# A change to a kernel

A Trainium2 kernel in raw Bass. Each change is traced through the code before it is run; then its result is given, and at the end why.

## The inputs

From the reference program:

~~~python
kernel_name = 'mk_gnn_ffn_d1_gnn_r8_95a2b8'
~~~

The reference program's inputs, by name, type and shape:

~~~text
x: float32 [12500, 256]
src: int32 [200000]
dst: int32 [200000]
edge_weight: float32 [200000]
L0_gnn_eps: float32 [1]
L0_gnn_W1: float32 [256, 256]
L0_gnn_b1: float32 [256]
L0_gnn_g1: float32 [256]
L0_gnn_be1: float32 [256]
L0_gnn_W2: float32 [256, 256]
L0_gnn_b2: float32 [256]
L0_gnn_g2: float32 [256]
L0_gnn_be2: float32 [256]
L0_ffn_W1: float32 [256, 1024]
L0_ffn_b1: float32 [1024]
L0_ffn_Wg: float32 [1024, 8]
L0_ffn_bg: float32 [8]
L0_ffn_Wd: float32 [8, 1024, 256]
L0_ffn_bd: float32 [8, 256]
~~~

## The kernel

This version passes the check below. Parts that the changes do not touch are left out, as marked.

~~~python
from contextlib import ExitStack
import concourse.bass as bass
from concourse import mybir
F32 = mybir.dt.float32
F32R = mybir.dt.float32r
F16 = mybir.dt.float16
BF16 = mybir.dt.bfloat16
I32 = mybir.dt.int32
ALU = mybir.AluOpType
ACT = mybir.ActivationFunctionType
AX = mybir.AxisListType
P = 128
N = 12500
E = 200000
D = 256
DH = D // P
HID = 1024
KC = HID // P
NE = 8
EPS = 1e-5
CH = 4
CN = CH * P
NCH = -(-N // CN)
NPAD = NCH * CN
LAST = NCH - 1
GT = 14
T2 = GT // 2
GE = GT * P
NG = -(-E // GE)
GLAST = E - (NG - 1) * GE
NBK = -(-N // P)
NB = NBK + 1
RUN = 4
QS = 4
RUNS = QS * P
QJ = QS * RUN
VALS = 5
SORTED = VALS * QJ
BATCH = 28
NBATCH = NG // BATCH
PITCH = 256
ROW = D + 4
ROW_ID = D
ROW_W = D + 1
PIECE = RUN * ROW
MAXRUNS = NG * RUNS
CAPR = 608
CROWS = CAPR * RUN
CJ = CROWS // P
# ... lines 50 to 56 stand in the diff
NOWHERE = PAIRS_E * CAP
STRAY = NOWHERE + P
REGION_ROWS = STRAY + CN
PAY_X = HID
PAY_GATE = HID + D
PAY_TOKEN = PAY_GATE + NE
PAY = PAY_TOKEN + 4
NO_TOKEN = 1 << 20
TTILES = N // P + NE
TURN_LOGITS_AT = 1
COUNT_AT = 3
XN_AT = 5
def ds(start, size):
    return bass.ds(start, size)
class Steps:
    def __init__(self, eng, sem):
        self.eng, self.sem = eng, sem
        self.restart()
    def restart(self):
        self.eng.sem_clear(self.sem)
        self.n = 0
    def link(self, ins):
        self.n += 1
        ins.then_inc(self.sem, 1)
        self.eng.wait_ge(self.sem, self.n)
ROOT_GUESS = float(0x5F3759DF)
class Memory:
    def __init__(self, nc, ctx, phase):
        self.nc, self.ctx, self.phase = nc, ctx, phase
    def sb(self, name, shape, dt=F32):
        return self.ctx.enter_context(self.nc.sbuf_tensor(f"{self.phase}_{name}", shape, dt))
    def ps(self, name, shape, dt=F32):
        return self.ctx.enter_context(self.nc.psum_tensor(f"{self.phase}_{name}", shape, dt))
# ... lines 90 to 96 left out
        self.after = m.sb("after", [P, P], BF16)
# ... lines 98 to 103 left out
        self.steps = m.sem("steps")
# ... lines 105 to 143 left out
class Edges:
    def __init__(self, m):
        self.of_bucket = m.sb("of_bucket", [P, NB, 2], BF16)
        self.of_row = m.sb("of_row", [P, P], BF16)
        self.of_run = m.sb("of_run", [P, RUNS], F16)
        self.run = m.sb("run", [P, QS])
# ... lines 150 to 155 left out
        self.only = m.sb("only", [P, BATCH - 1 + P], BF16)
        self.spread = m.sb("spread", [P, BATCH, P], F16)
        self.far = m.sb("far", [P, 1])
# ... lines 159 to 164 left out
        self.first = m.sb("first", [NB, NG])
# ... lines 166 to 168 left out
def sort_edges(nc, c, k, x, src, dst, weight, gnn_eps, plain):
    with ExitStack() as ctx:
# ... lines 171 to 173 left out
        total_x = m.sb("total_x", [P, 2, CH, 1])
        mean = m.sb("mean", [P, 2, CH, 1])
        squares = m.sb("squares", [P, 2, CH, 1])
        eps = m.sb("eps", [P, 1])
        std = m.sb("std", [P, 2, CH, 1])
        rstd = m.sb("rstd", [P, 2, CH, 1])
        lift = m.sb("lift", [P, 2, CH, 1])
        eps_in = m.sb("eps_in", [P, 1])
        hot = m.sb("hot", [P, BATCH, T2, NB, 2], BF16)
        least = m.sb("least", [NG, 1])
        most = m.sb("most", [NG, 1])
        strange = m.sb("strange", [NG, 1])
        ramp = m.sb("ramp", [P, P], I32)
        line = m.sb("line", [P, P], I32)
        down = m.sb("down", [P, 1], I32)
        rev = m.sb("rev", [P, NE], I32)
        of_bucket = m.sb("of_bucket", [P, NB, 2], I32)
        of_run = m.sb("of_run", [P, RUNS], I32)
        run = m.sb("run", [P, QS], I32)
        only = m.sb("only", [P, BATCH - 1 + P], I32)
        equal = m.sb("equal", [P, P])
        tiles = m.sb("tiles", [BATCH, T2, NB, 2])
        pairs = m.sb("pairs", [BATCH, T2, NB])
        upto = m.sb("upto", [BATCH, T2 + 1, NB])
        offset = m.sb("offset", [P, T2, NB, 2], F16)
        need_i = m.sb("need_i", [BATCH, NB], I32)
        need = m.sb("need", [BATCH, NB])
        base = m.sb("base", [BATCH, NB])
        place = m.sb("place", [P, BATCH, GT])
        where = m.sb("where", [P, BATCH, GT], I32)
        part = m.sb("part", [P, BATCH, GT], I32)
        runs = m.sb("runs", [NB, NG])
        runsT = m.sb("runsT", [NG, NB])
        earlier = m.sb("earlier", [NB, NG])
        total = m.sb("total", [NB, 1])
        start = m.sb("start", [NB, 1])
        at = m.sb("at", [NB, NG])
        moved = m.sb("moved", [NB, NG])
        moves = m.sb("moves", [NB, NG, 4], BF16)
        widest = m.sb("widest", [NB, 1])
        edge = m.sb("edge", [NB, NG])
        bad = m.sb("bad", [NB, 1])
        reached = m.sb("reached", [NB, 2, RUNS], BF16)
        dest = m.sb("dest", [P, NG, QS])
        raised = m.sb("raised", [P, 1])
        banks = m.ps("banks", [P, 2, 8, PITCH])
        ranks, counts = banks[:, 0], banks[:, 1]
        turned = banks.rearrange("p s (b h) f -> p s b (h f)", h=2)
        wide = counts.rearrange("p b f -> p (b f)").rearrange("p (g c) -> p g c", c=16)
        quarters = wide[:, 0:NG, :].rearrange("p g (q v) -> p g q v", v=4)
        raw = hot[:].rearrange("p g a b u -> p (g a b u)")
        nsrc, ndst, nw, nbits, nf = (raw[0:NG, 2 * GE * n:2 * GE * (n + 1)].bitcast(dt)
                                     for n, dt in enumerate((I32, I32, F32, I32, F32)))
        flat = raw[0:NG, 10 * GE:16 * GE].rearrange("p (a e) -> p a e", a=1 + VALS)
        spread = raw[:, 16 * GE:16 * GE + 2 * BATCH * P].bitcast(I32).rearrange("p (a m) -> p a m", a=BATCH)
        x_in = [m.sem(f"x_in{s}") for s in range(2)]
        edge_in = m.sem("edge_in")
        bases_in = m.sem("bases_in")
        eps_sem = m.sem("eps_in")
        pads_set = m.sem("pads_set")
        slot_set = m.sem("slot_set")
        iotas = m.sem("iotas")
        consts = m.sem("consts")
        eps_set = m.sem("eps_set")
        total_ready = m.sem("total_ready")
        mean_ready = m.sem("mean_ready")
        squares_ready = m.sem("squares_ready")
        std_ready = m.sem("std_ready")
        norm_ready = m.sem("norm_ready")
        xn_ready = m.sem("xn_ready")
        stored = [m.sem(f"stored{s}") for s in range(2)]
        flat_ready = m.sem("flat_ready")
        col_done = m.sem("col_done")
        col_kept = m.sem("col_kept")
        hot_ready = m.sem("hot_ready")
        counted = m.sem("counted")
# ... lines 250 to 269 left out
        with nc.Block() as block:
            @block.sync
            def _(sp):
                full = (NG - 1) * GE
                for to, a in ((nsrc, src), (ndst, dst), (nw, weight)):
                    sp.dma_start(to[0:MOST, :], a[0:MOST * GE].rearrange("(g e) -> g e", e=GE)).then_inc(edge_in, 16)
                sp.wait_ge(pads_set, 2)
                for to, a in ((nsrc, src), (ndst, dst), (nw, weight)):
                    sp.dma_start(to[MOST:NG - 1, :], a[MOST * GE:full].rearrange("(g e) -> g e", e=GE)).then_inc(edge_in, 16)
                    sp.dma_start(to[NG - 1:NG, 0:GLAST], a[full:E].rearrange("(o e) -> o e", o=1)).then_inc(edge_in, 16)
                sp.dma_start(ndst[NG - 1:NG, GLAST:GE],
                             dst[E - (GE - GLAST):E].rearrange("(o e) -> o e", o=1)).then_inc(edge_in, 16)
# ... lines 282 to 288 left out
                with nc.allow_non_contiguous_dma("the first target of each group"):
                    sp.dma_start(k.bases[0:1, 0:NG - 1],
                                 dst[0:full].rearrange("(o g e) -> o g e", o=1, e=GE)[:, :, 0]).then_inc(bases_in, 16)
# ... lines 292 to 311 left out
            def _(pool):
# ... lines 313 to 317 left out
                pool.iota(of_run[:], [[1, RUNS]], base=0, channel_multiplier=0).then_inc(iotas, 1)
# ... lines 319 to 326 left out
            def _(act):
# ... lines 328 to 364 left out
                turn(1, 1, 0)
                with act.Fori(1, LAST // 2, 1) as i:
                    turn(2 * i, 0, i)
                    turn(2 * i + 1, 1, i)
                turn(LAST, 0, LAST // 2)
                def reach(i, s):
                    if later(i, 2):
                        act.wait_ge(placed, i - 1)
                    act.activation(reached[:, s, :], k.of_run[0:NB, :], ACT.Sign, bias=edge[:, i:i + 1]).then_inc(reached_ready, 1)
                act.wait_ge(asked, 6)
                for n in range(NG):
                    reach(n, n % 2)
            @block.vector
            def _(dve):
                steps = Steps(dve, steps_sem)
                dve.wait_ge(iotas, 8)
                dve.tensor_scalar(c.ident[:], ramp[:], 0.0, None, ALU.is_equal)
                dve.tensor_scalar(k.ident16[:], ramp[:], 0.0, None, ALU.is_equal).then_inc(consts, 1)
                dve.tensor_scalar(c.after[:], ramp[:], 0.0, None, ALU.is_gt)
                dve.tensor_scalar(k.below[:], ramp[:], 0.0, None, ALU.is_gt)
                dve.tensor_copy(c.line[:], line[:])
                dve.tensor_copy(k.down[:], down[:])
                dve.tensor_copy(c.rev[:], rev[:])
                dve.memset(eps[:], EPS).then_inc(eps_set, 1)
                dve.memset(c.ones16[:], 1.0)
                dve.memset(k.ones[:], 1.0)
                dve.memset(upto[:, 0, :], 0.0)
                steps.link(dve.memset(offset[:], 0.0))
                dve.tensor_copy(k.of_bucket[:], of_bucket[:])
                dve.tensor_copy(k.of_row[:], line[:])
                dve.tensor_copy(k.of_run[:], of_run[:])
                dve.tensor_copy(k.run[:], run[:])
                steps.link(dve.tensor_scalar(k.far[:], down[:], float(NBK), FAR, ALU.is_equal, ALU.mult))
                dve.tensor_scalar(k.only[:], only[:], 0.0, None, ALU.is_equal)
                steps.link(dve.tensor_scalar(equal[:], ramp[:], 1.0, None, ALU.is_equal))
                steps.link(dve.tensor_tensor(k.change[:], c.ident[:], equal[:], ALU.subtract))
                steps.link(dve.tensor_scalar(k.change[:], k.change[:], 0.5, None, ALU.mult))
                dve.scalar_tensor_tensor(k.change[:, 0:1], k.far[:], 0.5 / FAR, k.change[:, 0:1], ALU.mult, ALU.add)
                steps.link(dve.tensor_scalar(equal[:], c.ident[:], SCALE, None, ALU.mult))
                steps.link(dve.tensor_tensor(k.rank[:], equal[:], k.below[:], ALU.add))
                dve.wait_ge(edge_in, 16 * 10)
                steps.restart()
                steps.link(dve.tensor_scalar(nbits, nsrc, 7, None, ALU.arith_shift_right))
                dve.tensor_copy(flat[:, 0], nbits).then_inc(flat_ready, 1)
                steps.link(dve.tensor_scalar(nsrc, nsrc, P - 1, None, ALU.bitwise_and))
                steps.link(dve.tensor_copy(nf, ndst))
                dve.tensor_copy(flat[:, 2], nsrc)
                steps.link(dve.tensor_copy(least[:], nf[:, 0:1]))
                steps.link(dve.tensor_scalar(nf, nf, least[:, 0:1], None, ALU.subtract))
                dve.tensor_copy(flat[:, 1], nf).then_inc(flat_ready, 2)
                steps.link(dve.tensor_copy(flat[:, 3], nw))
                dve.sem_inc(flat_ready, 1)
                dve.tensor_reduce(most[:], nf, AX.X, ALU.max)
                steps.link(dve.tensor_reduce(least[:], nf, AX.X, ALU.min))
                steps.link(dve.tensor_tensor(nw, nw, flat[:, 3], ALU.subtract))
                steps.link(dve.tensor_copy(flat[:, 4], nw))
                dve.sem_inc(flat_ready, 1)
                steps.link(dve.tensor_tensor(nw, nw, flat[:, 4], ALU.subtract))
                steps.link(dve.tensor_copy(flat[:, 5], nw))
                dve.sem_inc(flat_ready, 1)
                dve.wait_ge(iotas, 9)
                dve.tensor_scalar(k.spread[:], spread, 0.0, None, ALU.is_equal)
                steps.link(dve.tensor_scalar(most[:], most[:], float(P - 1), None, ALU.is_gt))
                steps.link(dve.scalar_tensor_tensor(strange[:], least[:], 0.0, most[:], ALU.is_lt, ALU.add))
                def means(i, s):
                    steps.restart()
                    if i == LAST:
                        dve.wait_ge(xn_ready, LAST - 1)
                        dve.memset(xt[:, 0], 0.0).then_inc(slot_set, 1)
                    dve.wait_ge(total_ready, i + 1)
                    dve.tensor_scalar(mean[:, s], total_x[:, s], -1.0 / D, None, ALU.mult).then_inc(mean_ready, 1)
                def scales(i, s):
                    dve.wait_ge(std_ready, i + 1)
# ... lines 438 to 440 left out
                    dve.tensor_tensor(lift[:, s], mean[:, s], rstd[:, s], ALU.mult).then_inc(norm_ready, 1)
# ... lines 442 to 452 left out
                def offsets(b):
                    steps.restart()
                    mine = slice(b * BATCH, (b + 1) * BATCH)
                    dve.wait_ge(counted, (b + 1) * BATCH)
                    steps.link(dve.tensor_copy(tiles[:].rearrange("g a b u -> g a (b u)"), counts[0:BATCH, 0:T2, 0:2 * NB]))
                    steps.link(dve.tensor_tensor(pairs[:], tiles[:, :, :, 0], tiles[:, :, :, 1], ALU.add))
                    for a in range(T2):
                        steps.link(dve.tensor_tensor(upto[:, a + 1, :], upto[:, a, :], pairs[:, a, :], ALU.add))
                    steps.link(dve.tensor_scalar(need_i[:], upto[:, T2, :], float(RUN - 1), None, ALU.add))
                    steps.link(dve.tensor_scalar(need_i[:], need_i[:], 2, None, ALU.arith_shift_right))
                    dve.tensor_copy(need[:], need_i[:]).then_inc(need_ready, 1)
                    dve.wait_ge(need_turned, b + 1)
                    dve.tensor_copy(runs[:, mine], ranks[0:NB, 0, 0:BATCH]).then_inc(runs_ready, 1)
                    dve.wait_ge(first_done, b + 1)
                    dve.tensor_copy(k.first[:, mine], ranks[0:NB, 4, 0:BATCH])
                    steps.link(dve.tensor_scalar(base[:], ranks[0:BATCH, 2, 0:NB], float(RUN), 1.0 - SCALE, ALU.mult, ALU.add))
                    steps.link(dve.tensor_tensor(pairs[:], upto[:, 0:T2, :], base[:].unsqueeze(1).to_broadcast([BATCH, T2, NB]), ALU.add))
                    dve.tensor_copy(offset[0:BATCH, :, :, 0], pairs[:])
                    dve.tensor_tensor(offset[0:BATCH, :, :, 1], pairs[:], tiles[:, :, :, 0], ALU.add).then_inc(offset_ready, 1)
                def highest(n):
                    for h, (a0, a1) in enumerate(HALVES):
                        dve.wait_ge(ranked, 2 * n + h + 1)
                        dve.tensor_reduce(place[:, n % BATCH, 2 * a0:2 * a1].rearrange("p (a u) -> p a u", u=2),
                                          ranks[:, a0:a1, 0:2 * NB].rearrange("p a (b u) -> p a u b", u=2)[:, :, :, 0:NBK],
                                          AX.X, ALU.max).then_inc(reduced, 1)
                def slots(b):
                    steps.restart()
                    mine = slice(b * BATCH, (b + 1) * BATCH)
                    dve.wait_ge(reduced, 2 * (b + 1) * BATCH)
                    steps.link(dve.tensor_scalar(where[:], place[:], 0.0, -1.0, ALU.max, ALU.add))
                    steps.link(dve.tensor_scalar(part[:], where[:], 2, P - 1, ALU.arith_shift_right, ALU.bitwise_and))
                    twice = [P, BATCH, GT, 2]
                    steps.link(dve.tensor_copy(k.row[:, mine], part[:].unsqueeze(3).to_broadcast(twice)))
                    steps.link(dve.tensor_scalar(part[:], where[:], 9, 2, ALU.arith_shift_right, ALU.logical_shift_left))
                    steps.link(dve.tensor_scalar(where[:], where[:], RUN - 1, None, ALU.bitwise_and))
                    steps.link(dve.tensor_tensor(part[:], part[:], where[:], ALU.bitwise_or))
                    steps.link(dve.tensor_copy(k.slot[:, mine], part[:].unsqueeze(3).to_broadcast(twice)))
                def totals():
                    steps.restart()
                    steps.link(dve.tensor_scalar(edge[:], k.first[:], -1.0, 0.5, ALU.mult, ALU.add))
                    dve.sem_inc(asked, 1)
                    dve.wait_ge(answered, 1)
                    dve.sem_inc(dve_turn, 1)
                    dve.tensor_copy(runsT[:], ranks[0:NG, 2, 0:NB]).then_inc(asked, 1)
                    dve.wait_ge(answered, 2)
                    dve.sem_inc(dve_turn, 1)
                    steps.link(dve.tensor_copy(earlier[:], ranks[0:NB, 4, 0:NG]))
                    steps.link(dve.tensor_tensor(total[:], earlier[:, NG - 1:NG], runs[:, NG - 1:NG], ALU.add))
                    dve.sem_inc(asked, 1)
                    dve.wait_ge(answered, 3)
                    dve.sem_inc(dve_turn, 1)
                    steps.link(dve.tensor_tensor(start[:], ranks[0:NB, 0, 0:1], k.far[0:NB, :], ALU.add))
                    dve.tensor_scalar(c.starts[:], ranks[0:1, 2, 0:NB], float(MAXRUNS), float(RUN), ALU.min, ALU.mult)
                    dve.scalar_tensor_tensor(at[:], earlier[:], start[:, 0:1], k.first[:], ALU.add, ALU.subtract).then_inc(asked, 1)
                    dve.wait_ge(answered, 4)
                    dve.sem_inc(dve_turn, 1)
                    steps.link(dve.tensor_copy(moved[:], ranks[0:NB, 4, 0:NG]))
                    for v in range(3):
                        steps.link(dve.tensor_copy(moves[:, :, v], moved[:]))
                        if v < 2:
                            steps.link(dve.tensor_tensor(moved[:], moved[:], moves[:, :, v], ALU.subtract))
                    steps.link(dve.memset(moves[:, :, 3], 0.5))
                    steps.link(dve.tensor_reduce(widest[:], k.first[:], AX.X, ALU.max))
                    steps.link(dve.tensor_scalar(bad[:], widest[:], float(RUNS), None, ALU.is_gt))
                    steps.link(dve.scalar_tensor_tensor(bad[:], total[:], float(CAPR), bad[:], ALU.is_gt, ALU.add))
                    dve.sem_inc(asked, 1)
                    dve.wait_ge(answered, 5)
                    dve.sem_inc(dve_turn, 1)
                    steps.link(dve.tensor_scalar(raised[:], ranks[:, 0, 0:1], 0.0, None, ALU.is_gt))
                    dve.tensor_copy(c.flag[:], raised[:])
                    dve.sem_inc(asked, 1)
                dve.wait_ge(col_done, COLS)
                dve.wait_ge(col_kept, 1)
                for n in range(BATCH):
                    buckets(n)
                for b in range(NBATCH):
                    offsets(b)
                    if b == NBATCH - 1:
                        totals()
                    for n in range(b * BATCH, (b + 1) * BATCH):
                        highest(n)
                        if n + BATCH < NG:
                            buckets(n + BATCH)
                    slots(b)
                dve.wait_ge(placed, NG)
                dve.sem_inc(dve_turn, 1)
                steps.link(dve.tensor_reduce(dest[:], quarters[:, :, :, 0:3], AX.X, ALU.add))
                dve.tensor_tensor(k.dest[:], dest[:], k.run[:].unsqueeze(1).to_broadcast([P, NG, QS]), ALU.add)
                dve.tensor_scalar(k.run_node[:], quarters[:, :, :, 3], NB / 2 - 1.0, float(P), ALU.add, ALU.mult)
                dve.wait_ge(eps_sem, 16)
                dve.tensor_scalar(c.eps1[:], eps_in[:], 1.0, None, ALU.add)
            @block.tensor
            def _(pe):
                pe.wait_ge(consts, 1)
                for a in range(COLS):
                    pe.wait_ge(flat_ready, a + 1)
                    if a >= 2:
                        pe.wait_ge(col_kept, a - 1)
                    for t in range(GT):
                        ins = pe.matmul(turned[:, a % 2, t // 4, t % 4 * NG:(t % 4 + 1) * NG],
                                        flat[:, a, t * P:(t + 1) * P], k.ident16[0:NG, 0:NG], start=True, stop=True)
                    ins.then_inc(col_done, 1)
# ... lines 555 to 565 left out
                def needs(b):
# ... lines 567 to 570 left out
                    pe.matmul(ranks[0:BATCH, 2, 0:NB], runs[:, mine], k.below[0:NB, 0:NB], start=True, stop=True)
                    pe.matmul(ranks[0:NB, 4, 0:BATCH], k.below[0:NB, 0:NB], runs[:, mine], start=True, stop=True).then_inc(first_done, 1)
# ... lines 573 to 585 left out
                def totals():
                    below = k.below[0:NB, 0:NB]
                    pe.wait_ge(asked, 1)
                    pe.matmul(ranks[0:NG, 2, 0:NB], runs[:], c.ident[0:NB, 0:NB], start=True, stop=True).then_inc(answered, 1)
# ... lines 590 to 592 left out
                    pe.matmul(ranks[0:NB, 0, 0:1], below, total[:], start=True, stop=True)
                    pe.matmul(ranks[0:1, 2, 0:NB], total[:], below, start=True, stop=True).then_inc(answered, 1)
# ... lines 595 to 597 left out
                    pe.matmul(ranks[:, 0, 0:1], k.ones[0:NB, :], bad[:], start=True, stop=False)
# ... lines 599 to 623 left out
def send_messages(nc, c, k, plain, messages):
    SLOTS = 4
    with ExitStack() as ctx:
# ... lines 627 to 636 left out
        msg = m.sb("msg", [P, SLOTS, QS, RUN, ROW])
        to = m.sb("to", [P, SLOTS, QS], I32)
        zeros = m.sb("zeros", [P, ROW])
        ps_found = m.ps("ps_found", [P, 512])
        ps_turned = m.ps("ps_turned", [P, 512])
        ps_local = m.ps("ps_local", [P, 2, RUN, P])
        ps_msg = m.ps("ps_msg", [P, 2, RUN, D])
# ... lines 644 to 669 left out
        runs_out = messages.rearrange("(r a) f -> r (a f)", a=RUN)
# ... lines 671 to 673 left out
            with eng.Fori(1, TURNS - 1, 1) as i:
                for u in range(SLOTS):
                    group(SLOTS * i + u, u, i)
            for u in range(SLOTS):
                group(NG - SLOTS + u, u, TURNS - 1)
        def comes(i, by):
            return not isinstance(i, int) or i + by < NG
        with nc.Block() as block:
            @block.sync
            def _(sp):
                def group(i, s, turn):
                    base = sp.value_load(k.bases[0:1, ds(i, 1)], min_val=0, max_val=N - 1)
                    if later(i, SLOTS):
                        sp.wait_ge(rest_ready, i - SLOTS + 1)
                    sp.dma_start(window[:, s, :], plain[ds(base, P), :]).then_inc(window_in[s], 16)
                sp.wait_ge(zero_set, 1)
                end = sp.value_load(c.starts[0:1, NBK:NB], min_val=0, max_val=MAXRUNS * RUN)
                sp.dma_start(messages[ds(end, CROWS), :].rearrange("(p j) f -> p j f", p=P),
                             zeros[:].unsqueeze(1).to_broadcast([P, CJ, ROW])).then_inc(zero_out, 16)
                all_groups(sp, group)
                sp.wait_ge(zero_out, 16)
            @block.gpsimd
            def _(pool):
                pool.memset(localT[:], 0.0).then_inc(localT_clear, 1)
                pool.memset(zeros[:], 0.0).then_inc(zero_set, 1)
                for s in range(SLOTS):
                    pool.memset(msg[:, s, :, :, ROW_W + 1:ROW], 0.0).then_inc(pads_set, 1)
                pool.wait_ge(pads_set, SLOTS)
                def group(i, s, turn):
                    pool.wait_ge(meta_ready, i + 1)
                    for q in range(QS):
                        pool.wait_ge(kept, QS * i + q + 1)
                        pool.sem_inc(pool_turn, 1)
# ... lines 707 to 713 stand in the diff
                    pool.wait_ge(sent[s], 16 * QS * TURNS)
            @block.vector
            def _(dve):
                steps = Steps(dve, steps_sem)
                def pairs(t):
                    return t.rearrange("p t (m u) -> p t m u", u=2)
                def rows_of(i, d):
                    if later(i, 2):
                        dve.wait_ge(sorted_, i - 1)
                    wide = [P, GT, P // 2, 2]
                    dve.tensor_tensor(pairs(in_row[:, d]), k.row[:, ds(i, 1), :, :].rearrange("p o t u -> p (o t) u").unsqueeze(2).to_broadcast(wide),
                                      k.of_row[:].rearrange("p (m u) -> p m u", u=2).unsqueeze(1).to_broadcast(wide),
                                      ALU.is_equal).then_inc(in_row_ready, 1)
                def slots_of(i, d):
                    once = [P, GT, QJ // 2, 2]
                    wide = [P, GT, VALS, QJ // 2, 2]
                    if later(i, 1):
                        dve.wait_ge(of_slot_ready, i)
                    steps.link(dve.tensor_tensor(
                        pairs(in_slot[:]), k.slot[:, ds(i, 1), :, :].rearrange("p o t u -> p (o t) u").unsqueeze(2).to_broadcast(once),
                        k.of_row[:, 0:QJ].rearrange("p (m u) -> p m u", u=2).unsqueeze(1).to_broadcast(once), ALU.is_equal))
                    if later(i, 2):
                        dve.wait_ge(sorted_, i - 1)
                    dve.tensor_tensor(
                        of_slot[:, d].rearrange("p t v (j u) -> p t v j u", u=2), pairs(in_slot[:]).unsqueeze(2).to_broadcast(wide),
                        k.vals[:, ds(i, 1), :, :, :].rearrange("p o t v u -> p (o t) v u").unsqueeze(3).to_broadcast(wide),
                        ALU.mult).then_inc(of_slot_ready, 1)
                def picks(i, q):
                    if later(i, 1):
                        dve.wait_ge(gathered, QS * (i - 1) + q + 1)
                    dve.wait_ge(cast_done, QS * i + q + 1)
                    dve.sem_inc(dve_turn, 1)
                    dve.tensor_scalar(pick[:, q * RUN:(q + 1) * RUN, :], ps_local[:, q % 2], k.down[:, 0:1], None,
                                      ALU.is_equal).then_inc(pick_ready, 1)
                def meta(i, s, d, turn):
# ... lines 749 to 755 left out
                    dve.tensor_tensor(msg[:, s, :, :, ROW_ID], found[:, d, 1, :].rearrange("p (q a) -> p q a", a=RUN),
                                      k.run_node[:, ds(i, 1), :].rearrange("p o q -> p (o q)").unsqueeze(2).to_broadcast([P, QS, RUN]),
# ... lines 758 to 762 left out
                def group(i, s, turn):
                    steps.restart()
                    near, far = (s + 1) % SLOTS, (s + 2) % SLOTS
# ... lines 766 to 776 left out
                    if comes(i, 2):
                        meta(i + 2, far, far % 2, turn if s + 2 < SLOTS else turn + 1)
# ... lines 779 to 794 left out
            def _(pe):
# ... lines 796 to 810 left out
                def cast(i, d, q):
# ... lines 812 to 815 left out
                    for a in range(RUN):
                        ins = pe.matmul(ps_local[:, q % 2, a, :], k.spread[:, q * RUN + a, :], localT[:, d, :], start=True, stop=True)
                    ins.then_inc(cast_done, 1)
                def gather(i, s, q):
# ... lines 820 to 824 left out
                    for a in range(RUN):
                        for part in range(2):
                            ins = pe.matmul(ps_msg[:, q % 2, a, :], pick[:, q * RUN + a, :], parts[:, s % 2, part, :],
# ... lines 828 to 898 left out
def collect(nc, c, layers, src, dst, weight, plain, messages, hid):
    with ExitStack() as ctx:
        m = Memory(nc, ctx, "coll")
        rows = m.sb("rows", [P, CH, CA, ROW])
        rows2 = m.sb("rows2", [P, 2, CJ - CA, ROW])
# ... lines 904 to 943 left out
        def all_buckets(eng, bucket):
# ... lines 945 to 949 left out
            for u in range(NBK - LAST * CH):
                bucket(LAST * CH + u, u, LAST)
        def buckets_in_turn(eng, bucket):
# ... lines 953 to 955 left out
            for u in range(NBK - LAST * CH):
                bucket(LAST * CH + u, u, LAST)
        def chunks_in_turn(eng, chunk):
            with eng.Fori(0, NG - 1, 1) as g:
                chunk(g * GE, False)
            chunk(E - GE, True)
# ... lines 962 to 971 left out
        def own_sum(dve, s, first):
            return dve.scalar_tensor_tensor(sums[:, s, :], own[:, s, :], c.eps1[:, 0:1], first, ALU.mult, ALU.add)
# ... lines 974 to 979 left out
        with nc.Block() as block:
            @block.sync
            def _(sp):
                general = sp.value_load(c.flag[0:1, 0:1], min_val=0, max_val=1)
                def bucket(b, u, i):
                    s = u % 2
                    at = sp.value_load(c.starts[0:1, ds(b, 1)], min_val=0, max_val=MAXRUNS * RUN)
                    mine = messages[ds(at, CROWS), :].rearrange("(p j) f -> p j f", p=P)
# ... lines 988 to 996 left out
                def slow_bucket(b, u, i):
                    def chunk(e, final):
                        sp.wait_ge(chunk_free, 1)
                        sp.sem_clear(chunk_free)
                        for to, a in ((src_col, src), (dst_col, dst), (w_col, weight)):
                            with nc.allow_non_contiguous_dma("edges in columns"):
                                sp.dma_start(to[:], a[ds(e, GE)].rearrange("(t p) -> p t", p=P)).then_inc(chunk_in, 16)
# ... lines 1004 to 1031 left out
            def _(dve):
                general = dve.value_load(c.flag[0:1, 0:1], min_val=0, max_val=1)
                steps = Steps(dve, steps_sem)
                dve.memset(hid[:, LAST, :, (NBK - LAST * CH) * P:CN], 0.0)
                steps.link(dve.tensor_scalar(nodes[:], c.line[:], float(-P), None, ALU.add))
# ... lines 1037 to 1045 left out
                def bucket(b, u, i):
# ... lines 1047 to 1050 left out
                    steps.link(dve.tensor_scalar(nodes[:], nodes[:], float(P), None, ALU.add))
                    for h, (j0, j1) in enumerate(HALVES):
# ... lines 1053 to 1060 left out
                        for j in range(max(j0, CX), j1):
                            ins = dve.tensor_scalar(hot_of(s, j), nodes[:], node_of(u, j),
                                                    weight_of(u, j), ALU.is_equal, ALU.mult)
                        ins.then_inc(hot_ready, 1)
                        if h == 0:
                            dve.wait_ge(high_ready, b + 1)
                            dve.sem_inc(dve_turn, 1)
                            for j in range(CX):
                                ins = dve.scalar_tensor_tensor(features(u, j).bitcast(F32R), features(u, j), weight_of(u, j),
                                                               high[:, s, j, :].bitcast(F32), ALU.mult, ALU.subtract)
# ... lines 1071 to 1073 left out
                def slow_bucket(b, u, i):
                    steps.restart()
                    dve.memset(acc, 0.0)
                    steps.link(dve.tensor_scalar(nodes[:], nodes[:], float(P), None, ALU.add))
                    def chunk(e, final):
# ... lines 1079 to 1082 left out
                        if final:
                            full, over = divmod(GE - GLAST, P)
# ... lines 1085 to 1088 left out
                        for t in range(GT):
                            ins = dve.tensor_scalar(hot[:, t, :], nodes[:], source[:, t:t + 1], w_col[:, t:t + 1],
                                                    ALU.is_equal, ALU.mult)
# ... lines 1092 to 1101 left out
                with dve.Else():
                    all_buckets(dve, bucket)
                    finish(NBK - 1, (NBK - 1) % 2, (NBK - 1) // 2 + 1)
            @block.tensor
            def _(pe):
# ... lines 1107 to 1146 left out
                with pe.Else():
                    all_buckets(pe, bucket)
                    turn(NBK - 1, (NBK - 1) % 2)
            @block.scalar
            def _(act):
# ... lines 1152 to 1173 left out
                with act.Else():
                    all_buckets(act, bucket)
                    keep(NBK - 1, LAST, (NBK - 1) % CH)
def linear(nc, c, layers, gating, hid, scale, shift):
    with ExitStack() as ctx:
# ... lines 1179 to 1217 left out
        with nc.Block() as block:
# ... lines 1219 to 1236 left out
            def _(dve):
# ... lines 1238 to 1245 left out
                def affine(a, sc, sh, base):
# ... lines 1247 to 1255 left out
                    steps.link(dve.tensor_tensor(sc[:], tmp[:], vec[:, a, 1, :], ALU.mult))
                    steps.link(dve.tensor_tensor(tmp[:], mv[:, :, 0], sc[:], ALU.mult))
# ... lines 1258 to 1370 left out
def gate(nc, c, layers, gating, x, wd, hid, expert_w, scale, shift, regions, ends, sent):
    with ExitStack() as ctx:
# ... lines 1373 to 1403 left out
        first = m.sb("first", [P, NE])
# ... lines 1405 to 1455 left out
        def later(i, by=1):
# ... lines 1457 to 1461 left out
        with nc.Block() as block:
# ... lines 1463 to 1563 left out
            def _(dve):
# ... lines 1565 to 1577 left out
                steps.link(dve.tensor_scalar(stray[:], token[:], float(STRAY), None, ALU.add))
                steps.link(dve.tensor_copy(first[:], first_i[:]))
# ... lines 1580 to 1597 left out
                def guess():
                    steps.link(dve.tensor_scalar(v, mv[:, :, 1], EPS, None, ALU.add))
                    steps.link(dve.tensor_scalar(r.bitcast(I32), v.bitcast(I32), 1, None, ALU.arith_shift_right))
                    steps.link(dve.tensor_scalar(r.bitcast(I32), r.bitcast(I32), -1.0, ROOT_GUESS, ALU.mult, ALU.add))
                def closer():
                    steps.link(dve.scalar_tensor_tensor(half[:], r, -0.5, r, ALU.mult, ALU.mult))
                    steps.link(dve.tensor_tensor(half[:], half[:], v, ALU.mult))
                    steps.link(dve.scalar_tensor_tensor(r, half[:], 1.5, r, ALU.add, ALU.mult))
                def normalise(i, s):
                    if later(i):
                        dve.wait_ge(xn_turned, i)
                    for j in range(CH):
                        ins = dve.tensor_scalar(xn[:, j, :], x2[:, s, j, :], mv[:, j, 0:1],
                                                rstd[:, j, 0:1], ALU.subtract, ALU.mult)
# ... lines 1612 to 1622 left out
                def choose(i, s):
# ... lines 1624 to 1629 left out
                    steps.link(dve.scalar_tensor_tensor(key[:], gates, 0.0, c.rev[:].unsqueeze(1).to_broadcast(wide),
                                                        ALU.is_ge, ALU.mult))
                    steps.link(dve.tensor_reduce(best[:], key[:], AX.X, ALU.max))
                    steps.link(dve.tensor_tensor(chosen[:], key[:], best[:].unsqueeze(2).to_broadcast(wide), ALU.is_equal))
                    if is_last(i):
                        steps.link(dve.tensor_scalar(real[:], token[:], float(N), None, ALU.is_lt))
                        steps.link(dve.tensor_tensor(chosen[:], chosen[:], real[:].unsqueeze(2).to_broadcast(wide), ALU.mult))
                    dve.tensor_tensor(chosen16[:], chosen[:], sign[:].unsqueeze(1).to_broadcast(wide), ALU.mult).then_inc(chosen_ready, 1)
                    steps.link(dve.tensor_scalar(token[:], token[:], float(CN), None, ALU.add))
                def find_places(i, s):
                    dve.wait_ge(place_done, i + 1)
                    steps.link(dve.tensor_tensor(place[:], ps_place[:, 0:CH, :], first[:].unsqueeze(1).to_broadcast(wide), ALU.add))
                    steps.link(dve.tensor_tensor(place[:], place[:], chosen[:], ALU.mult))
                    if is_last(i):
                        steps.link(dve.tensor_reduce(where[:], place[:], AX.X, ALU.add))
                        steps.link(dve.tensor_scalar(real[:], real[:], -1.0, 1.0, ALU.mult, ALU.add))
                        steps.link(dve.tensor_tensor(real[:], real[:], stray[:], ALU.mult))
# ... lines 1647 to 1650 left out
                    steps.link(dve.tensor_tensor(first[:], first[:], ps_place[:, CH, :], ALU.add))
# ... lines 1652 to 1686 left out
                steps.link(dve.tensor_scalar(sign[:], sign[:], 0.5 * (P - 1), -0.5 * (P - 1), ALU.mult, ALU.add))
                steps.link(dve.tensor_tensor(ends[:], first[:], sign[:], ALU.add))
# ... lines 1689 to 1781 left out
def experts(nc, c, w_sb, bd, regions, ends, last_pay, last_where, sent, out):
    SLOTS = 6
    with ExitStack() as ctx:
# ... lines 1785 to 1799 left out
        first = m.sb("first", [P, NE], I32)
# ... lines 1801 to 1807 left out
        total = m.sb("total", [P, 2, 1])
# ... lines 1809 to 1854 left out
        with nc.Block() as block:
# ... lines 1856 to 1875 left out
            def _(pool):
                pool.iota(tile_i[:], [[1, TTILES]], base=0, channel_multiplier=0).then_inc(iotas, 1)
                pool.iota(index_i[:], [[1, NE]], base=0, channel_multiplier=0).then_inc(iotas, 1)
                pool.iota(first[:], [[CAP, PAIRS_E], [CAP - P, 2]], base=0, channel_multiplier=0).then_inc(iotas, 1)
# ... lines 1880 to 1882 left out
                pool.memset(none[:, PAY_TOKEN:PAY_TOKEN + 1], float(NO_TOKEN)).then_inc(none_set, 1)
# ... lines 1884 to 1889 left out
                def tile(i, u, turn):
                    pool.wait_ge(res_ready, i + 1)
                    pool.sem_inc(pool_turn, 1)
                    pool.indirect_dma_start(
                        out=out[:, :], out_offset=bass.IndirectOffsetOnAxis(ap=token[:, u % 2, :], axis=0),
                        in_=res[:, u % 2, :], in_offset=None, bounds_check=N - 1, oob_is_err=False,
# ... lines 1896 to 1900 left out
            def _(act):
# ... lines 1902 to 1907 left out
                def tile(i, u, turn):
# ... lines 1909 to 1919 left out
                    act.activation(expd[:, s, :], pay[:, u % SLOTS, PAY_GATE:PAY_GATE + NE], ACT.Exp,
                                   accum_out=total[:, s, :]).then_inc(total_ready, 1)
                all_tiles(act, tile)
            @block.vector
            def _(dve):
# ... lines 1925 to 1933 left out
                steps.link(dve.tensor_tensor(cum[:], ends[:], first[:], ALU.subtract))
                steps.link(dve.tensor_tensor(cum[:], cum[:], sign[:], ALU.mult))
                steps.link(dve.tensor_scalar(cum[:], cum[:], float(P - 1), None, ALU.add))
# ... lines 1937 to 1943 left out
                steps.link(dve.tensor_tensor(offset[:], offset[:], sign[:], ALU.mult))
                steps.link(dve.scalar_tensor_tensor(offset[:], offset[:], float(P), first[:], ALU.mult, ALU.add))
# ... lines 1946 to 1948 left out
                steps.link(dve.scalar_tensor_tensor(past_wide[:], across(tile_f), float(P), along(sign), ALU.mult, ALU.mult))
                steps.link(dve.tensor_tensor(past_wide[:], past_wide[:], along(offset), ALU.add))
                steps.link(dve.tensor_tensor(wide[:], across(expert), along(index), ALU.is_equal))
                steps.link(dve.tensor_tensor(wide[:], wide[:], past_wide[:], ALU.mult))
                steps.link(dve.tensor_reduce(row[:], wide[:], AX.X, ALU.add))
                steps.link(dve.tensor_scalar(tile_f[:], expert[:], float(NE), float(NOWHERE), ALU.is_equal, ALU.mult))
                steps.link(dve.tensor_tensor(row_i[:], row[:], tile_f[:], ALU.add))
                steps.link(dve.tensor_scalar(expert_i[:], expert[:], float(NE - 1), None, ALU.min))
# ... lines 1957 to 1970 left out
                def tile(i, u, turn):
# ... lines 1972 to 1984 left out
                    steps.link(dve.reciprocal(prob[:, s, :], total[:, s, :]))
                    dve.scalar_tensor_tensor(res[:, s, :], res[:, s, :], prob[:, s, :],
                                             pay[:, u % SLOTS, PAY_X:PAY_X + D], ALU.mult, ALU.add).then_inc(res_ready, 1)
# ... lines 1988 to 1993 left out
                    s = u % 2
                    pe.wait_ge(pay_in[u % SLOTS], 16 * (turn + 1))
                    if later(i, 2):
                        pe.wait_ge(hT_ready, i - 1)
                    for k in range(KC):
                        ins = pe.transpose(ps_t[:, s, k, :], pay[:, u % SLOTS, k * P:(k + 1) * P], c.ident[:])
                    ins.then_inc(turned, 1)
                def multiply(i, s):
                    e = pe.value_load(expert_i[0:1, ds(i, 1)], min_val=0, max_val=NE - 1)
                    pe.wait_ge(hT_ready, i + 1)
                    if later(i, 2):
                        pe.wait_ge(res_ready, i - 1)
                    for k in range(KC):
                        for h, w in ((hT_hi, w_hi), (hT_hi, w_lo), (hT_lo, w_hi)):
                            ins = pe.matmul(ps_y[:, s, 0:D], h[:, s, k, :], w[:, ds(e, 1), k, :].rearrange("p o f -> p (o f)"),
                                            start=(k == 0 and h is hT_hi and w is w_hi), stop=(k == KC - 1 and h is hT_lo))
                    ins.then_inc(y_done, 1)
                turn_tile(0, 0, 0)
                turn_tile(1, 1, 0)
                pe.wait_ge(w_hi_ready, NE)
                pe.wait_ge(w_split, 2 * NE)
                multiply(0, 0)
                for u in range(2, U):
                    turn_tile(u, u, 0)
                    multiply(u - 1, (u - 1) % 2)
                with pe.Fori(1, FULL, 1) as i:
                    for u in range(U):
                        turn_tile(U * i + u, u, i)
                        multiply(U * i + u - 1, (u - 1) % 2)
                for u in range(TTILES - U * FULL):
                    turn_tile(U * FULL + u, u, FULL)
                    multiply(U * FULL + u - 1, (u - 1) % 2)
                multiply(TTILES - 1, (TTILES - 1) % 2)
# ... lines 2027 to 2033 stand in the diff
        c = Constants(m)
        ends = m.sb("ends", [P, NE], I32)
        scale = m.sb("scale", [P, DH])
        shift = m.sb("shift", [P, DH])
        sent = [m.sem(f"sent{s}") for s in range(2)]
        with ExitStack() as ctx:
            k = Edges(Memory(nc, ctx, "edges"))
            sort_edges(nc, c, k, x, src, dst, edge_weight, gnn_eps, plain)
            send_messages(nc, c, k, plain, messages)
        with ExitStack() as ctx:
            nodes = Memory(nc, ctx, "nodes").sb("hid", [P, NCH, DH, CN])
            hid = nodes[:]
            expert_w = hid.rearrange("p c h n -> p (c h n)")[:, 0:NE * KC * D].rearrange("p (e k f) -> p e k f", e=NE, k=KC)
            layers = Layers(Memory(nc, ctx, "layers"),
                            ((gnn_w1, (gnn_b1, gnn_g1, gnn_be1)), (gnn_w2, (gnn_b2, gnn_g2, gnn_be2))))
            collect(nc, c, layers, src, dst, edge_weight, plain, messages, hid)
            gating = Gating(Memory(nc, ctx, "gating"), ffn_w1, ffn_b1, ffn_wg, ffn_bg)
            linear(nc, c, layers, gating, hid, scale, shift)
            last_pay, last_where = gate(nc, c, layers, gating, x, ffn_wd, hid, expert_w, scale, shift, regions, ends, sent)
        experts(nc, c, expert_w, ffn_bd, regions, ends, last_pay, last_where, sent, out)
_INS = ['x', 'src', 'dst', 'edge_weight', 'L0_gnn_eps', 'L0_gnn_W1', 'L0_gnn_b1', 'L0_gnn_g1', 'L0_gnn_be1',
        'L0_gnn_W2', 'L0_gnn_b2', 'L0_gnn_g2', 'L0_gnn_be2', 'L0_ffn_W1', 'L0_ffn_b1', 'L0_ffn_Wg', 'L0_ffn_bg',
        'L0_ffn_Wd', 'L0_ffn_bd']
def kernel(**inputs):
    import numpy as _np
    import concourse.bacc as _bacc
    from concourse.bass_utils import run_bass_kernel_spmd as _run
    nc = _bacc.Bacc("TRN2", target_bir_lowering=False, num_devices=1)
    arrays, args = {}, []
    for name in _INS:
        a = _np.ascontiguousarray(inputs[name])
        arrays[f"in_{name}_dram"] = a
        args.append(nc.dram_tensor(f"in_{name}_dram", a.shape, mybir.dt.from_np(a.dtype), kind="ExternalInput").ap())
    args.append(nc.dram_tensor("out_0_dram", [N, D], F32, kind="ExternalOutput").ap())
    gnn_ffn(nc, *args)
    return _run(nc, [arrays], core_ids=[0]).results[0]["out_0_dram"]
~~~

## The check

Each version is built for the chip and then run in the instruction-level simulator with its race detector on. The run must end, and the outputs must be finite and agree with the reference within bounds. A version can fail by a data race, a semaphore race, a deadlock, NaN or inf, wrong values, a read of memory that it has not written, or a refusal by the build. The simulator fills memory that was never written with NaN and refuses most reads of bytes that still belong to an earlier tile. The race detector takes semaphore waits and drains, with what follows from them, as order. Queue order serves between TensorE's matmuls and transposes, except in the row-tile case below; on another engine it does not order a compute instruction's write after an earlier compute instruction's read, whatever the distance. It also counts as data races, when nothing orders them, two engines on one PSUM bank and 32-partition quadrant, reads included; two matmuls from different row tiles of one tiling mode into one bank and quadrant; and two Pool instructions in which different Q7 cores both read or both write the same 16 partitions, the cores being counted from each operand's start partition. A wait on an engine's compute instruction covers its earlier compute instructions. Most reads of SBUF or PSUM bytes last written under another tensor's name are refused, padding included.

## Change 1, to the kernel above

~~~diff
--- before.py
+++ after.py
@@ -50,7 +50,9 @@
 CA = 10
 CX = 4
 NO_SOURCE = 127 * P
-FAR = float(1 << 20)
+FAR = 1024.0
+MOST_RUNS = NG * (GE // RUN + NBK)
+ROOM = MOST_RUNS + int(FAR) + RUNS
 SCALE = 2048.0
 CAP = -(-(N + 2 * (P - 1)) // 8) * 8
 PAIRS_E = NE // 2
@@ -707,7 +709,6 @@
                         pool.indirect_dma_start(
                             out=runs_out[:, :], out_offset=bass.IndirectOffsetOnAxis(ap=to[:, s, q:q + 1], axis=0),
                             in_=msg[:, s, q, :, :].rearrange("p a f -> p (a f)"), in_offset=None,
-                            bounds_check=MAXRUNS - 1, oob_is_err=False,
                         ).then_inc(sent[s], 16)
                 all_groups(pool, group)
                 for s in range(SLOTS):
@@ -2027,7 +2028,7 @@
 def gnn_ffn(nc, x, src, dst, edge_weight, gnn_eps, gnn_w1, gnn_b1, gnn_g1, gnn_be1, gnn_w2, gnn_b2, gnn_g2, gnn_be2,
             ffn_w1, ffn_b1, ffn_wg, ffn_bg, ffn_wd, ffn_bd, out):
     plain = nc.dram_tensor("node_rows", [NPAD, D], F32).ap()
-    messages = nc.dram_tensor("messages", [(MAXRUNS + CAPR) * RUN, ROW], F32).ap()
+    messages = nc.dram_tensor("messages", [ROOM * RUN, ROW], F32).ap()
     regions = nc.dram_tensor("regions", [REGION_ROWS, PAY], F32).ap()
     with ExitStack() as whole:
         m = Memory(nc, whole, "all")
~~~

### Trace

1. Hunks in order.
 - Constants: `FAR` falls from 2^20 to 1024. `MOST_RUNS` and `ROOM` are new. `FAR` feeds `k.far`, `k.change` and `start`.
 - `send_messages`, Pool: the scatter of `msg[:, s, q]` into `runs_out` loses `bounds_check=MAXRUNS - 1, oob_is_err=False`. It counts on `sent[s]`.
 - `gnn_ffn`: DRAM tensor `messages` goes from `(MAXRUNS + CAPR) * RUN` rows to `ROOM * RUN`.

2. Numbers. GE = 1792, NG = 112, NBK = 98, NB = 99, RUNS = 512, MAXRUNS = 57344. MOST_RUNS = 112 * (448 + 98) = 61152 and ROOM = 61152 + 1024 + 512 = 62688 runs. `messages` grows from 231808 to 250752 rows, about 261 MB, small against the HBM. Both new names use only constants defined above them.

3. Is the arithmetic with `FAR` still exact? `k.far` is 1024 on partition 98 and 0 elsewhere. `0.5 / FAR` times 1024 adds 0.5 to `k.change[98, 0]`, as 2^20 did. `at` for bucket 98 is now about S + 1024 less `first`, S being the total of runs; that is under 2^16 with halves after `k.change`. Three bf16 pieces in `moves` hold that. No precision is lost.

4. Can an index leave the tensor? Bucket 98 takes runs r >= `first[98, g]`, giving dest = `earlier[98, g]` + S + 1024 - `first[98, g]` + r. A source below 12500 shifted right by 7 is at most 97. The tail's source fill is in left-out lines; `NO_SOURCE = 127 * P` suggests bucket 127, outside NB, so `earlier[98, g]` = 0. The greatest dest is 61152 + 1024 + 511 = 62687 = ROOM - 1. In bounds.

5. Do those rows meet what is read or zeroed? `c.starts` comes from `ranks[0:1, 2, 0:NB]`, without `far`, so `end` is S * 4 and the zero fill covers runs S to S + 607. Unused runs start at S + 1024. `collect` reads 608 runs from a start not above S, so it ends before S + 608. The greatest slice end is 229376 + 2432 = 231808, inside the tensor. The values read by `collect` are untouched.

6. What of the unused runs against each other? Before, dest was at least 2^20, above `MAXRUNS - 1`, and the check dropped them. Now they are written. For groups 0, 55 and 110 the first unused run has r = `first[98, g]`, so dest = S + 1024 + 0 in each. The expression has no g left, since `earlier[98, g]` = 0.

7. Are there unused runs? For spread sources, 1792 / 98 is about 18.3 edges per bucket, about 4.95 runs after rounding up, so near 485 of 512. Some 27 runs per group stay unused, at S + 1024 to about S + 1050. The last group has 1088 edges, near 315 runs, so near 197 unused. Groups 0 and 1 thus both write rows (S + 1024) * 4 onward. Within one group r differs, so no row repeats there.

8. Does a wait order those writes? Pool's `group` waits `meta_ready` at i + 1 and `kept` at `QS * i + q + 1`, then issues and counts on `sent[s]`. With group 0 in slot 0 and group 1 in slot 1, the visible Pool waits on `sent[s]` stand after `all_groups`. Waits on `sent` before a message slot is refilled would be in left-out lines. Even so, with SLOTS = 4 they would cover group i - 4, not i - 1. `kept` is produced from the msg copy of group 1, in another slot, and needs nothing of group 0's DMA. Pool queue order does not close it: the Trainium skill (DMA: Bandwidth & Descriptors) says that two DMAs on one queue are not ordered in completion and only the full semaphore count shows the data landed.

9. Would whole-tensor tracking hide or create this? `out=runs_out[:, :]` also named the whole tensor in the passing kernel, whose scatters were equally unordered but landed on disjoint runs. A detector going by actual rows therefore accepts the old kernel and sees an overlap now. One blind to scatters would pass both; the printed lines do not decide that.

10. Other places. `msg` is the same source with the same pads; its SBUF read existed before. `sent[s]` still gets 16 per DMA, so `16 * QS * TURNS` holds with TURNS = 28. No wait loses its increment, so there is no hang. A scatter without a bounds check has in-range indices.

11. Weighing: space, bounds, zero fill and values close. What remains is the overlap in DRAM at run S + 1024 by scatters of neighbouring groups, with no wait between them. The bytes are never read, so no wrong value should follow. The forecast is a data race in DRAM, with doubt only on how the detector follows scattered rows.

Verdict before the run: it fails with a data race (chance of passing: 33 in 100).

### Result

The version failed with a data race.

~~~text
RaceCondition: Single-core race (core 0)
WRITE(messages) without proper synchronization with prior op WRITE(messages) that updates send_sent0 to 64, but this WRITE only waited on send_sent0 >= 0. Both are SDMA packets (numbered per (queue, engine) ring, over the whole run, in the order their producers registered them): prior is packet #3 on SWDGE queue 0 (qPoolDynamic) engine 10; current is packet #7 on SWDGE queue 0 (qPoolDynamic) engine 9: different SDMA engines of one queue, and nothing but a waited semaphore orders packets across engines. Remedy: wait the earlier DMA's semaphore before issuing the later one, or keep every packet  [cut]
Prior Instruction I-4337 :  PL DMACopy out=[dt.float32@messages_set:[[1040, 62688], [1, 1040]]] in=[dt.float32@send_msg_set+3120:[[16640, 128], [1, 1040]], dt.int32@send_to_set+3:[[16, 128], [1, 1]], R[Pool_last_index_4335]] queue=qPoolDynamic mode=Copy oob_is_err=True cce_op=AluOpType.bypass single_packet=False ant_dge_precooked=False  update:S[send_sent0]+=16
Current Instruction I-4358 :  PL DMACopy out=[dt.float32@messages_set:[[1040, 62688], [1, 1040]]] in=[dt.float32@send_msg_set+7280:[[16640, 128], [1, 1040]], dt.int32@send_to_set+7:[[16, 128], [1, 1]], R[Pool_last_index_4356]] queue=qPoolDynamic mode=Copy oob_is_err=True cce_op=AluOpType.bypass single_packet=False ant_dge_precooked=False  update:S[send_sent1]+=16
~~~

## Trying a fix

Steps 6 to 8 found it: I-4337 (`send_to_set+3`, slot 0) and I-4358 (`+7`, slot 1) share unused rows; `send_sent0` 64 is unwaited. The remedy is cut off. Counting unused runs into bucket 98's `runs` makes destinations distinct; `total[98]` must then escape the `CAPR` test.

~~~diff
--- before.py
+++ after.py
@@ -493,4 +493,7 @@
                     steps.restart()
                     steps.link(dve.tensor_scalar(edge[:], k.first[:], -1.0, 0.5, ALU.mult, ALU.add))
+                    steps.link(dve.tensor_scalar(at[:], k.first[:], -1.0 / FAR, RUNS / FAR, ALU.mult, ALU.add))
+                    steps.link(dve.tensor_scalar(at[:], at[:], 0.0, None, ALU.max))
+                    steps.link(dve.scalar_tensor_tensor(runs[:], at[:], k.far[0:NB, 0:1], runs[:], ALU.mult, ALU.add))
                     dve.sem_inc(asked, 1)
                     dve.wait_ge(answered, 1)
@@ -517,4 +520,5 @@
                     steps.link(dve.tensor_reduce(widest[:], k.first[:], AX.X, ALU.max))
                     steps.link(dve.tensor_scalar(bad[:], widest[:], float(RUNS), None, ALU.is_gt))
+                    steps.link(dve.scalar_tensor_tensor(total[:], k.far[0:NB, :], -float(CAPR), total[:], ALU.mult, ALU.add))
                     steps.link(dve.scalar_tensor_tensor(bad[:], total[:], float(CAPR), bad[:], ALU.is_gt, ALU.add))
                     dve.sem_inc(asked, 1)
~~~

`earlier[98, g]` becomes the number of unused runs in earlier groups, so every group gets its own range from S + 1024. Used and unused runs together stay within `MOST_RUNS`, so `ROOM` suffices. Scaling by 1/1024 is exact. The exclusive prefix likely leaves `start` and `c.starts` alone, and the lowered `total[98]` raises no flag. The risk lies in left-out matmul lines that read `runs` otherwise; a pass is likely. Chance of passing: 84 in 100.

The patched version passed the check.

The run confirms that disjoint ranges end the race, and no further fault showed; the patched version was not run on a chip. The patch cures the overlap and adds no wait between scatters, so their overlap in time and the whole change stay. Given up is the plain meaning of `runs` and `total` on partition 98. The clamp at 0 was not tested alone. That `start` and `c.starts` stay as they were rests partly on left-out lines, as the forecast's "likely" says; so does the meaning given to `earlier[98, g]`, whose matmul is not printed.

## Why change 1 failed

The rule that decides the case is that being on one queue does not order one DMA's write after an earlier DMA's write, and no waited semaphore orders these two; it comes from the message and from the Trainium skill (DMA: Bandwidth & Descriptors). Before the change, unused runs lay at 2^20 or more, and `bounds_check=MAXRUNS - 1, oob_is_err=False` dropped them.

On a chip the order of these writes is open too, but `collect` reads end by S + 608, so the contested bytes are never read: by the code, only the checker objects (not run).

The trace in hindsight. Steps 6 to 8 decided it: the g-free destination, about 27 unused runs per group, and no wait from group 1 on group 0's `sent[0]`.

Step 7 is loose: "near 315 runs, so near 197 unused". By its own method, 1088 / 98 / 4 + 0.375 is 3.15 per bucket, so about 309 runs and 203 unused; nothing rests on it.

Step 9's doubt is settled: the patched version passes with the same scatters to `runs_out[:, :]`, so the detector follows the rows actually written. Step 4 guessed the tail's source bucket, and step 8 left the slot-refill waits open, both being in left-out lines.

To carry over. When a bounds check that discarded unused scatter rows is replaced by a real spill area, check that the spill destinations differ between DMAs that no waited semaphore orders, as well as that they fit in the tensor.
